# A change to a kernel

A Trainium2 kernel in raw Bass. Each change is traced through the code before it is run; then its result is given, and at the end why.

## The inputs

From the reference program:

~~~python
kernel_name = 'mk_gnn_preln_d4_gnn_r16_37f8c3'
~~~

The reference program's inputs, by name, type and shape:

~~~text
x: float32 [3125, 64]
src: int32 [103125]
dst: int32 [103125]
edge_attr_32: float32 [103125, 32]
edge_attr_64: float32 [103125, 64]
edge_weight: float32 [103125]
edge_weight_n2: float32 [103125]
L0_gnn_W: float32 [64, 64]
L0_gnn_b: float32 [64]
L0_gnn_deg_coeff: float32 [2]
L0_gnn_coeff_param: float32 [3]
L0_gnn_scale_param: float32 [1]
L1_gnn_We: float32 [32, 64]
L1_gnn_be: float32 [64]
L1_gnn_W1: float32 [64, 64]
L1_gnn_b1: float32 [64]
L1_gnn_W2: float32 [64, 64]
L1_gnn_b2: float32 [64]
L1_gnn_eps_gin: float32 []
L1_gnn_gamma: float32 [64]
L1_gnn_beta: float32 [64]
L2_gnn_node_ln_w: float32 [64]
L2_gnn_node_ln_b: float32 [64]
L2_gnn_node_W: float32 [32, 64]
L2_gnn_node_b: float32 [32]
L2_gnn_edge_ln_w: float32 [64]
L2_gnn_edge_ln_b: float32 [64]
L2_gnn_edge_W: float32 [32, 64]
L2_gnn_edge_b: float32 [32]
L2_gnn_red_ln_w: float32 [64]
L2_gnn_red_ln_b: float32 [64]
L2_gnn_red_W: float32 [64, 64]
L2_gnn_red_b: float32 [64]
L3_gnn_W_l: float32 [64, 384]
L3_gnn_W_r: float32 [64, 384]
L3_gnn_att: float32 [6, 64]
L3_gnn_bias: float32 [64]
~~~

## The kernel

This version passes the check below. Parts that the changes do not touch are left out, as marked.

~~~python
import numpy as np
from contextlib import ExitStack, contextmanager
import concourse.bass as bass
from concourse import mybir
F32 = mybir.dt.float32
I32 = mybir.dt.int32
F16 = mybir.dt.float16
BF16 = mybir.dt.bfloat16
ALU = mybir.AluOpType
ACT = mybir.ActivationFunctionType
AX = mybir.AxisListType.X
DVE = mybir.EngineType.DVE
SP = mybir.EngineType.SP
P = 128
N = 3125
E = 103125
D = 64
B = 8
ROWS = B * P
BATCHES = -(-E // (2 * ROWS)) * 2
TILES = BATCHES * B
PAIRS = BATCHES // 2
NB = -(-(N + P) // P)
NPAD = NB * P
PB = 2 * B
# ... lines 26 to 30 left out
H = 6
HP = H // 2
HALF = D // 2
# ... lines 34 to 36 left out
class Ctx:
    def __init__(self, nc, phase=""):
        self.nc, self.phase = nc, phase
        self.stack = ExitStack()
        self.used = []
    def sb(self, name, shape, dtype=F32):
        return self.stack.enter_context(self.nc.sbuf_tensor(self.phase + name, shape, dtype))
    def ps(self, name, shape, dtype=F32):
        return self.stack.enter_context(self.nc.psum_tensor(self.phase + name, shape, dtype))
    def sem(self, name):
        self.used.append(self.nc.alloc_semaphore(self.phase + name))
        return self.used[-1]
    def sems(self, *names):
        return [self.sem(n) for n in names]
    def __enter__(self):
        self.stack.__enter__()
        return self
    def __exit__(self, *a):
        if self.used and not a[0]:
            self.nc.clear_and_free_semaphores(self.used)
            self.nc.all_engine_barrier()
        return self.stack.__exit__(*a)
# ... lines 59 to 62 left out
        self.engine, self.sem, self.count = engine, sem, 0
# ... lines 64 to 87 left out
def wait_past(engine, sem, value):
    if not isinstance(value, int) or value > 0:
        engine.wait_ge(sem, value)
def over(ap, n):
    return ap.unsqueeze(2).to_broadcast([ap.shape[0], ap.shape[1], n])
def rows_over(ap, n):
    return ap.unsqueeze(1).to_broadcast([ap.shape[0], n, ap.shape[1]])
def tiles3(ap, a=B):
    return ap.rearrange("p (a b) -> p a b", a=a)
def setup(nc, k, ins):
    with Ctx(nc, "setup_") as c:
        loaded, chain_s, pool_s, act_s, z_ready, soft_ready, done, x_loaded = c.sems(
# ... lines 100 to 102 left out
        norm = Norm(c, k)
# ... lines 104 to 108 left out
        Wlr, tmp = c.sb("Wlr", [P, H * D]), c.sb("tmp", [P, H * D])
        Watt = c.sb("Watt", [P, H])
        loads = [
            (k.vectors[:, :], ins["vectors"].partition_broadcast(P)),
            (k.src_i[:, :], ins["src_t"]), (k.dst_i[:, :], ins["dst_t"]),
            (w1[:, :], ins["w_t"]), (w2[:, :], ins["w2_t"]),
            (base_i[:, :], ins["dst_t"][0:1, :].to_broadcast([P, TILES])),
            (k.W0[0:D, :], ins["W0"]), (k.W0[D:D + 1, :], ins["b0"]),
# ... lines 117 to 122 stand in the diff
            (Wlr[0:D, :], ins["Wl"]), (Wlr[D:P, :], ins["Wr"]),
        ]
        for j in range(HP):
# ... lines 126 to 128 left out
        with nc.Block() as block:
            @block.sync
            def _(sp):
                sp.dma_start(k.x[:, :, :], ins["x"].rearrange("(p b) d -> p b d", p=P)).then_inc(x_loaded, 16)
                for dst, src in loads[8:]:
                    sp.dma_start(dst, src).then_inc(loaded, 16)
# ... lines 135 to 143 left out
            def _(act):
                for dst, src in loads[:8]:
                    act.dma_start(dst, src).then_inc(loaded, 16)
# ... lines 147 to 151 left out
                act.activation(zc[:, :], zb[:, :], ACT.Exp, scale=-1.0).then_inc(act_s, 1)
                act.activation(small[:, 2:3], small[:, 1:2], ACT.Exp, scale=-1.0).then_inc(act_s, 1)
                act.activation(k.coeff_e[:, :], k.coeff_d[:, :], ACT.Exp).then_inc(act_s, 1)
                act.wait_ge(act_s, 5)
                act.activation(zb[:, :], zc[:, :], ACT.Ln, bias=1.0).then_inc(soft_ready, 1)
                act.activation(small[:, 3:4], small[:, 2:3], ACT.Ln, bias=1.0).then_inc(soft_ready, 1)
            @block.vector
            def _(dve):
# ... lines 160 to 195 left out
                                       ALU.mult))
                step(dve.tensor_scalar(k.w_pos[:, :], w1[:, :], k.coeff_s[:, 0:1], None, ALU.mult))
                step(dve.tensor_scalar(k.w_neg[:, :], w1[:, :], k.coeff_s[:, 1:2], None, ALU.mult))
# ... lines 199 to 204 stand in the diff
                att = k.att_z[:, :].rearrange("p (h f) -> p h f", h=H)
                step(dve.tensor_tensor(tmp[:, :], Wlr[:, :], k.att_row[:, :], ALU.mult))
                step(dve.tensor_reduce(Watt[:, :], tiles3(tmp[:, :], H), AX, ALU.add))
                step(dve.tensor_copy(Wz[:, :, 0:D], tiles3(Wlr[:, :], H)))
# ... lines 209 to 213 left out
        with nc.psum_tensor("fold", [P, 512], F32) as fold, nc.Block() as block:
            @block.tensor
            def _(pe):
# ... lines 217 to 222 stand in the diff
                          start=True, stop=True).then_inc(done, 1)
            @block.vector
            def _(dve):
# ... lines 226 to 231 stand in the diff
                    dve.tensor_scalar(k.rR[o:o + D, D:2 * D], own, -1.0 / D, None, ALU.add)
                dve.tensor_tensor(k.ec[:, :], fold[:, 128:128 + HALF], k.eb[:, :], ALU.add)
                dve.tensor_tensor(k.rc[:, :], fold[:, 192:192 + D], k.rb[:, :], ALU.add)
def block_columns(ap, b):
    return ap.rearrange("p (q b) -> p b q", b=NB)[:, b, :]
class Norm:
    def __init__(self, c, k):
        self.k = k
# ... lines 240 to 245 stand in the diff
        step(dve.tensor_reduce(s[:, 0, :], in_, AX, ALU.add))
        step(dve.scalar_tensor_tensor(out, over(s[:, 0, :], D), -1.0 / D, in_, ALU.mult, ALU.add))
        step(dve.tensor_tensor(tmp, out, out, ALU.mult))
        dve.tensor_reduce(s[:, 1, :], tmp, AX, ALU.add).then_inc(self.var_ready, 1)
        dve.wait_ge(self.std_ready, self.n_dve)
        step(dve.reciprocal(s[:, 3, :], s[:, 2, :]))
        if relu:
            step(dve.scalar_tensor_tensor(out, out, 0.0, over(s[:, 3, :], D), ALU.max, ALU.mult))
        else:
            step(dve.tensor_tensor(out, out, over(s[:, 3, :], D), ALU.mult))
    def act(self, act):
        self.n_act += 1
        act.wait_ge(self.var_ready, self.n_act)
        act.activation(self.stat[:, 2, :], self.stat[:, 1, :], ACT.Sqrt, bias=self.k.eps[:, :],
                       scale=1.0 / D).then_inc(self.std_ready, 1)
def transposed(pe, k, ps, src):
    for b in range(NB):
        last = pe.transpose(ps[0:D, b * P:(b + 1) * P], src[:, b, :], k.ident[:, :])
    return last
def node0(nc, k):
    with Ctx(nc, "node0_") as c:
        step_s, hT_ready, hTs_ready, wh_ready, nsq_ready, nrm_ready, row_ready, stored = c.sems(
# ... lines 268 to 270 left out
        hT = c.sb("h_t", [D + 1, NPAD])
        ps = c.ps("node_ps", [P, 4096])
        with nc.Block() as block:
            @block.scalar
            def _(act):
                act.wait_ge(nsq_ready, 1)
                act.activation(k.wh[:, :, D], nsq[:, :], ACT.Sqrt).then_inc(nrm_ready, 1)
            @block.vector
            def _(dve):
                step = Chain(dve, step_s)
                step(dve.memset(hT[D:D + 1, :], 1.0))
                dve.wait_ge(hT_ready, 1)
                dve.tensor_copy(hT[0:D, :], ps[0:D, 0:NPAD]).then_inc(hTs_ready, 1)
# ... lines 284 to 288 left out
            def _(pe):
                transposed(pe, k, ps, k.h).then_inc(hT_ready, 1)
# ... lines 291 to 296 left out
            def _(sp):
                sp.wait_ge(nrm_ready, 1)
                sp.dma_start(k.t_wh.rearrange("(p b) d -> p b d", p=P), k.wh[:, :, :]).then_inc(stored, 16)
                sp.wait_ge(stored, 16)
def node1(nc, k):
    with Ctx(nc, "node1_") as c:
        step_s, hb_ready, agg_ready, stored = c.sems(
            "dve_step", "hb_ready", "sums_in_psum", "table_stored")
        norm = Norm(c, k)
        agg = c.ps("sums_ps", [P, 2048])
        with nc.Block() as block:
# ... lines 308 to 314 left out
            def _(sp):
                sp.wait_ge(hb_ready, 1)
                sp.dma_start(k.t_h.rearrange("(p b) d -> p b d", p=P), k.t1[:, :, :]).then_inc(stored, 16)
                sp.wait_ge(stored, 16)
# ... lines 319 to 322 left out
            def _(dve):
                step = Chain(dve, step_s)
                dve.wait_ge(agg_ready, 1)
                step(dve.scalar_tensor_tensor(k.t1[:, :, :], k.wh[:, :, 0:D], k.coeff_s[:, 2:3],
                                              tiles3(agg[:, 0:NB * D], NB), ALU.mult, ALU.add))
                step(dve.tensor_tensor(k.x[:, :, :], k.x[:, :, :], k.t1[:, :, :], ALU.add))
# ... lines 329 to 429 stand in the diff
                sp.wait_ge(stored, 16)
def node3(nc, k):
    with Ctx(nc, "node3_") as c:
        step_s, a_ready, h_ready, stored = c.sems("dve_step", "sums_in_psum", "h_ready", "table_stored")
        norm = Norm(c, k)
        deg = c.sb("deg", [P, 2, NB])
        ps = c.ps("node_ps", [P, 8, 512])
        PER = 7
        with nc.Block() as block:
            @block.tensor
            def _(pe):
                pe.wait_ge(step_s, 1)
# ... lines 442 to 450 left out
            def _(dve):
# ... lines 452 to 454 left out
                for g in range(-(-NB // PER)):
                    b0, b1 = g * PER, min(NB, (g + 1) * PER)
# ... lines 457 to 463 left out
                dve.sem_inc(h_ready, 1)
            @block.sync
            def _(sp):
                sp.wait_ge(h_ready, 1)
                sp.dma_start(k.t_h3.rearrange("(p b) d -> p b d", p=P), k.h[:, :, :]).then_inc(stored, 16)
                sp.wait_ge(stored, 16)
def node4(nc, k, out):
    L = 1.0507009873554805
    A = 1.6732632423543772
    with Ctx(nc, "node4_") as c:
        step_s, one_summed, two_summed, oT_ready, copied, o_ready, m_ready, e_ready, x_ready, stored = c.sems(
            "dve_step", "summed_by_gpsimd", "summed_by_vector", "heads_t_in_psum", "heads_t_ready", "heads_in_psum", "negative_part_ready", "exp_ready", "x_ready", "out_stored")
        ps = c.ps("node_ps", [P, 4096])
        half = NPAD // 1024 * 512
        oT = k.accT2[0:D, 0:NPAD]
        def part(acc, j):
            return acc[:, j * NPAD:(j + 1) * NPAD]
        with nc.Block() as block:
# ... lines 482 to 505 left out
            def _(dve):
# ... lines 507 to 511 left out
                dve.tensor_copy(oT[:, half:NPAD], ps[0:D, half:NPAD]).then_inc(copied, 1)
# ... lines 513 to 515 left out
                dve.tensor_scalar(k.h[:, :, :], k.t1[:, :, :], 0.0, None, ALU.min).then_inc(m_ready, 1)
                step(dve.tensor_scalar(k.t1[:, :, :], k.t1[:, :, :], 0.0, L, ALU.max, ALU.mult))
                step(dve.tensor_tensor(k.x[:, :, :], k.x[:, :, :], k.t1[:, :, :], ALU.add))
                dve.wait_ge(e_ready, 1)
                step(dve.tensor_scalar(k.t2[:, :, :], k.t2[:, :, :], -1.0, L * A, ALU.add, ALU.mult))
                dve.tensor_tensor(k.x[:, :, :], k.x[:, :, :], k.t2[:, :, :], ALU.add).then_inc(x_ready, 1)
            @block.sync
            def _(sp):
                full = N // NB
                sp.wait_ge(x_ready, 1)
                sp.dma_start(out[0:full * NB, :].rearrange("(p b) d -> p b d", b=NB),
                             k.x[0:full, :, :]).then_inc(stored, 16)
                sp.dma_start(out[full * NB:N, :].rearrange("(p b) d -> p b d", p=1),
                             k.x[full:full + 1, 0:N - full * NB, :]).then_inc(stored, 16)
                sp.wait_ge(stored, 32)
class Gather:
    def __init__(self, c, k, table, slot, free):
        self.k, self.table, self.slot, self.free = k, table, slot, free
        self.idx = [c.sb(f"gather_idx{h}", [P, B], I32) for h in (0, 1)]
        self.gate = c.sem("pool_gate")
        self.idx_loaded = [c.sem(f"idx_loaded{h}") for h in (0, 1)]
        self.gathered = [c.sem(f"gathered{h}") for h in (0, 1)]
    def load(self, sp, t, h):
        wait_past(sp, self.gathered[h], B * 16 * t)
        sp.dma_start(self.idx[h][:, :], self.k.src_t[:, bass.ds(t * 2 * B + h * B, B)]
                     ).then_inc(self.idx_loaded[h], 16)
    def gather(self, nc, pool, t, h, kept=None):
        n = 2 * t + h + 1
        pool.wait_ge(self.idx_loaded[h], 16 * (t + 1))
        pool.wait_ge(self.free, n)
        if kept:
            wait_past(pool, kept[h], 16 * t)
        pool.sem_inc(self.gate, 1)
        for j in range(B):
# ... lines 550 to 557 stand in the diff
def window_starts(nc, k, engine, t, h):
    return nc.values_load_multi_w_load_instructions(
        k.dst_i[0:1, bass.ds(t * 2 * B + h * B, B)], [engine], min_val=0, max_val=N,
        skip_runtime_bounds_check_because="dst is a node's number, 0 to N - 1, or N in the padding")[1]
def onehot(dve, k, out, t, h, row):
    a = row.shape[1]
    own = k.dst_rel[:, bass.ds(t * 2 * B + h * B, B)].unsqueeze(2).unsqueeze(3)
    return dve.tensor_tensor(out.rearrange("p b (a w) -> p b a w", a=a), own.to_broadcast([P, B, a, P // a]),
                             row.unsqueeze(1).to_broadcast([P, B, a, P // a]), ALU.is_equal)
def edge0(nc, k):
# ... lines 568 to 573 left out
    with Ctx(nc, "edge0_") as c:
        idx = [c.sb(f"gather_idx{q}", [P, PB], I32) for q in (0, 1)]
# ... lines 576 to 580 left out
        col = [c.sb(f"src_col{q}", [P, PB]) for q in (0, 1)]
# ... lines 582 to 591 left out
        acc = c.ps("sums_ps", [P, 7, 512])
        idx_loaded = [c.sem(f"idx_loaded{q}") for q in (0, 1)]
        gathered = [c.sem(f"gathered{q}") for q in (0, 1)]
        rows_loaded = [c.sem(f"rows_loaded{h}") for h in (0, 1)]
# ... lines 596 to 613 left out
        with nc.Block() as block:
# ... lines 615 to 643 left out
            def _(pe):
# ... lines 645 to 654 left out
                def add_up(t, q, j):
# ... lines 656 to 662 left out
                    first = isinstance(t, int) and t == 0 and j == 0
# ... lines 664 to 682 left out
            def _(act):
                def rows(t, q, part):
                    a, b = PARTS[part]
                    act.wait_ge(wc_ready, 3 * t + part + 1)
                    wait_past(act, v_done, t - 1)
                    act.activation(wcs[q][:, a:b, :], parts_of(b - a), ACT.Copy).then_inc(wc_read, 1)
# ... lines 689 to 859 left out
def accumulate(nc, dve, k, ps, rows, t, h, n, added):
    for j, base in enumerate(window_starts(nc, k, DVE, t, h)):
        dve.wait_ge(added[j - 2], n if j != 1 else n + 1)
        acc = k.acc[j % 2][0:rows, bass.ds(base, P)]
        dve.tensor_tensor(acc, acc, ps[0:rows, j, :], ALU.add).then_inc(added[j], 1)
def edge1(nc, k):
    with Ctx(nc, "edge1_") as c:
# ... lines 867 to 876 left out
        ga = Gather(c, k, k.t_h, lambda h, j: g[h][:, j, :], m_ready)
        added = [c.sem(f"added{j}") for j in range(B)]
        cleared = c.sem("accumulators_cleared")
        row_ready = c.sem("columns_in_psum")
        with nc.Block() as block:
# ... lines 882 to 921 left out
            def _(act):
                act.sem_inc(msg_ready, 2)
                def body(t, last):
                    for h in (0, 1):
# ... lines 926 to 928 left out
                        act.activation(msg[h][:, :, :], m[h][:, :, :], ACT.Relu).then_inc(msg_ready, 1)
                pairs(act, body)
            @block.vector
            def _(dve):
                dve.sem_inc(added[B - 2], 1)
                dve.sem_inc(added[B - 1], 2)
                for acc in k.acc:
                    dve.memset(acc, 0.0).then_inc(cleared, 1)
# ... lines 937 to 939 left out
                dve.wait_ge(cleared, 2)
                def body(t, last):
                    for h in (0, 1):
                        n = 2 * t + h + 1
                        if not (last and h):
                            onehot(dve, k, oh[1 - h][:, :, :], t + h, 1 - h, row[:, :, :]).then_inc(oh_ready, 1)
# ... lines 946 to 954 stand in the diff
        catT = c.sb("cat_t", [P, B // 2, P])
        junk = c.sb("squares", [P, 2, B, D])
        st = c.sb("stat", [P, 6, B])
        he = c.sb("he_pre", [P, B, HALF])
        he2 = c.sb("he_pre2", [P, B, HALF])
        u, u2 = c.sb("u", [P, B, D]), c.sb("u2", [P, B, D])
        hep = c.ps("he_ps", [P, B, P])
        catTp = c.ps("cat_t_ps", [P, B // 2, P])
# ... lines 963 to 975 stand in the diff
        row, ec, rc = fixed[:, 0:P].unsqueeze(1), fixed[:, P:P + HALF], fixed[:, 2 * P:2 * P + D]
        with nc.Block() as block:
            @block.sync
# ... lines 979 to 992 stand in the diff
                    pe.wait_ge(ea_ready[h], 16 * tt)
                    for i in range(B // 2):
                        for a in (0, 1):
                            half = slice(a * D, (a + 1) * D)
                            mm = pe.matmul(hep[:, 4 * a + i, 0:HALF + D], ea[h][half, i, :], k.eR[half, :],
                                           start=True, stop=True)
                    mm.then_inc(hep_ready, 1)
# ... lines 1000 to 1005 left out
                pe.sem_inc(catTp_ready, 2)
                edge_part(0, 1)
                pe.wait_ge(ones_ready, 1)
                def body(t, first, last):
                    for h in (0, 1):
                        n = 2 * t + h + 1
                        pe.wait_ge(ga.gathered[h], B * 16 * (t + 1))
                        pe.wait_ge(cat_ready, n)
# ... lines 1014 to 1016 left out
                        mm.then_inc(catTp_ready, 1)
                        if not (last and h):
                            edge_part(1 - h, t + 1 + h)
                        pe.wait_ge(catT_ready, n)
# ... lines 1021 to 1027 left out
                        mm.then_inc(rp_ready, 1)
# ... lines 1029 to 1036 left out
            def _(act):
                def root(ps, q, n, sq, ready):
# ... lines 1039 to 1043 left out
                    act.activation(st[:, 3 * q + 1, :], st[:, 3 * q, :], ACT.Sqrt, bias=k.eps[:, :],
                                   scale=1.0 / D).then_inc(ready, 1)
# ... lines 1046 to 1059 left out
            def _(dve):
# ... lines 1061 to 1068 left out
                def edge_row(n, h):
# ... lines 1070 to 1078 left out
                    for a in (0, 1):
                        part = he2[:, 4 * a:4 * a + 4, :]
# ... lines 1081 to 1129 left out
        kept = [c.sem(f"rows_kept{h}") for h in (0, 1)]
        stored = [c.sem(f"scores_stored{h}") for h in (0, 1)]
# ... lines 1132 to 1135 left out
        ga = Gather(c, k, k.t_h3, lambda h, j: g[h][:, j, :], hcTp_ready)
# ... lines 1137 to 1139 left out
                def load(t, h):
                    n = 2 * t + h + 1
                    sp.wait_ge(hcTp_ready, n)
                    sp.wait_ge(oht_ready, n)
                    sp.dma_start(drow[h][:, :], k.dst_row[bass.ds(2 * t + h, 1), :].to_broadcast([P, ROWS])
                                 ).then_inc(rows_ready[h], 16)
                    for j, base in enumerate(window_starts(nc, k, SP, t, h)):
                        sp.dma_start(win[h][:, j, :], k.t_h3[bass.ds(base, P), :]
                                     ).then_inc(win_ready[h], 16)
# ... lines 1149 to 1172 left out
                def turn(n, h, tt):
                    pe.wait_ge(hcT_ready, n)
                    pe.wait_ge(oht_ready, n + 2)
                    pe.wait_ge(win_ready[h], B * 16 * tt)
                    pe.wait_ge(ga.gathered[h], B * 16 * tt)
                    for j in range(B):
                        cols = slice(j * P, (j + 1) * P)
                        pe.matmul(hcTp[D:P, cols], win[h][:, j, :], oht[h][:, cols], start=True, stop=True)
                        mm = pe.matmul(hcTp[0:D, cols], g[h][:, j, :], k.ident[:, :], start=True, stop=True)
                    mm.then_inc(hcTp_ready, 1)
# ... lines 1183 to 1287 left out
def softmax(nc, k):
    Q = P
# ... lines 1290 to 1297 left out
        src = c.sb("src", [Q, TILES], I32)
        loop = c.sb("loop", [Q, 1, TILES])
# ... lines 1300 to 1305 left out
        loaded, step_s, edge_ready, edgeT_ready, carryT_ready, carry_ready, m_ready, p_ready, a_ready, stored = c.sems(
            "loaded", "dve_step", "edge_ready", "edge_t_ready", "carry_t_ready", "carry_ready",
            "shifted_ready", "exp_ready", "alpha_ready", "alpha_stored")
        ps = c.ps("carry_ps", [P, 512])
# ... lines 1310 to 1400 left out
def edge3b(nc, k):
    POOL_T, ACT_T = range(0, 5), range(5, 8)
    with Ctx(nc, "edge3b_") as c:
# ... lines 1404 to 1409 left out
        sums = [c.ps(f"sums_ps{i}", [P, HP, P]) for i in range(4)]
# ... lines 1411 to 1420 left out
        def weigh(engine, h, tiles):
            a, b = tiles[0], tiles[-1] + 1
            rows = st[h][:, a:b, :].unsqueeze(2).to_broadcast([P, b - a, H, D])
            weights = al[h][:, :, a:b].rearrange("p h b -> p b h").unsqueeze(3).to_broadcast([P, b - a, H, D])
            return engine.tensor_tensor(hp[h][:, a:b, :, :], rows, weights, ALU.mult)
        with nc.Block() as block:
            @block.sync
            def _(sp):
                def body(t, last):
                    for h in (0, 1):
                        n = 2 * t + h + 1
                        at = bass.ds(2 * t + h, 1)
# ... lines 1433 to 1452 left out
            def _(act):
                act.sem_inc(hp_act, 2)
                def body(t, last):
                    for h in (0, 1):
# ... lines 1457 to 1460 left out
                        for j in ACT_T:
                            for a in range(H):
                                w = act.activation(hp[h][:, j, a, :], st[h][:, j, :], ACT.Copy,
                                                   scale=al[h][:, a, j:j + 1])
# ... lines 1465 to 1494 left out
            def _(dve):
# ... lines 1496 to 1510 left out
                def body(t, last):
                    for h in (0, 1):
# ... lines 1513 to 1515 left out
                        for j, base in enumerate(window_starts(nc, k, DVE, t, h)):
                            dve.wait_ge(summed[j], n + 2 if j == B - 1 else n)
                            dve.wait_ge(added[j - 2], n + starts[j - 2] - (j < 2))
                            acc = acc3[j % 2][:, :, bass.ds(base, P)]
                            dve.tensor_tensor(acc, acc, sums[j % 4][:, :, :], ALU.add).then_inc(added[j], 1)
                pairs(dve, body)
def build(nc, ins, out):
# ... lines 1523 to 1526 left out
    k.t_hn = dram("table_hn", (NPAD, HALF))
    k.t_h3 = dram("table_h3", (NPAD, D))
    k.kept = dram("kept_rows", (BATCHES, P, B * D))
# ... lines 1530 to 1533 left out
    with Ctx(nc) as c:
        k.x = c.sb("x", [P, NB, D])
        k.h = c.sb("h", [P, NB, D])
        k.t1 = c.sb("t1", [P, NB, D])
        k.wh = c.sb("wh", [P, NB, WH])
        k.local = c.sb("local", [P, NB, D])
# ... lines 1540 to 1546 left out
        k.ident = c.sb("ident", [P, P])
        k.row0 = c.sb("row0", [P, P])
        k.stacked = c.sb("stacked", [P, D])
        k.col0 = c.sb("col0", [P, 1])
        k.tiny = c.sb("tiny", [P, 1])
# ... lines 1552 to 1561 stand in the diff
        k.coeff_s = c.sb("coeff_s", [P, 3])
        k.eps1 = c.sb("eps1", [P, 1])
        k.We = c.sb("We", [32, D])
        k.W1 = c.sb("W1", [D, D])
# ... lines 1566 to 1571 stand in the diff
        k.rlw = c.sb("rlw", [D, 1])
        k.rlb = c.sb("rlb", [D, 1])
        k.rW = c.sb("rW", [D + 1, D])
# ... lines 1575 to 1580 left out
        k.rR = c.sb("rR", [P, 2 * D])
        k.ec = c.sb("ec", [P, HALF])
        k.rc = c.sb("rc", [P, D])
# ... lines 1584 to 1593 left out
        with Ctx(nc, "layers_") as layers:
            k.accT = layers.sb("accT", [P, HP * NPAD])
            k.hT = k.accT[0:D + 1, NPAD:2 * NPAD]
# ... lines 1597 to 1604 stand in the diff
                k.accT2 = layer.sb("accT2", [P, HP * NPAD])
                softmax(nc, k)
                edge3b(nc, k)
                node4(nc, k, out)
def kernel(x, src, dst, edge_attr_32, edge_attr_64, edge_weight, edge_weight_n2, L0_gnn_W, L0_gnn_b,
# ... lines 1610 to 1616 left out
    def padded(a, rows, fill=0):
# ... lines 1618 to 1633 left out
    def col(a):
        return np.ascontiguousarray(np.asarray(a).reshape(-1, 1))
# ... lines 1636 to 1638 left out
    arrays = {
# ... lines 1640 to 1643 left out
        "w_t": by_tile(edge_weight), "w2_t": by_tile(edge_weight_n2),
        "ea32": by_batch_t(edge_attr_32), "ea64": by_half_batch_t(edge_attr_64),
        "W0": L0_gnn_W, "b0": row(L0_gnn_b),
# ... lines 1647 to 1652 stand in the diff
        "rWT": np.asarray(L2_gnn_red_W).T, "rb": row(L2_gnn_red_b),
# ... lines 1654 to 1661 stand in the diff
    ins = {name[3:]: nc.dram_tensor(name, a.shape, mybir.dt.from_np(a.dtype), kind="ExternalInput").ap()
           for name, a in arrays.items()}
    out = nc.dram_tensor("out", (N, D), F32, kind="ExternalOutput").ap()
    build(nc, ins, out)
    return _run(nc, [arrays], core_ids=[0]).results[0]["out"]
~~~

## The check

Each version is built for the chip and then run in the instruction-level simulator with its race detector on. The run must end, and the outputs must be finite and agree with the reference within bounds. A version can fail by a data race, a semaphore race, a deadlock, NaN or inf, wrong values, a read of memory that it has not written, or a refusal by the build. The simulator fills memory that was never written with NaN and refuses most reads of bytes that still belong to an earlier tile.

## Change 1, to the kernel above

~~~diff
--- before.py
+++ after.py
@@ -117,6 +117,7 @@
             (k.We[:, :], ins["We"]), (k.W1[:, :], ins["W1"]), (k.b1[:, :], ins["b1"]),
             (k.W2[0:D, :], ins["W2"]), (k.W2[D:D + 1, :], ins["b2"]),
             (k.nW[0:D, :], ins["nWT"]), (k.nW[D:D + 1, :], ins["nb"]),
+            (k.nlw[:, :], ins["nlw"]), (k.nlb[:, :], ins["nlb"]),
             (k.elw[:, :], ins["elw"]), (k.elb[:, :], ins["elb"]), (k.eW[:, :], ins["eWT"]),
             (k.rlw[:, :], ins["rlw"]), (k.rlb[:, :], ins["rlb"]),
             (k.rW[0:D, :], ins["rWT"]), (k.rW[D:D + 1, :], ins["rb"]),
@@ -199,6 +200,9 @@
                 step(dve.tensor_scalar(k.src_f[:, :], k.src_f[:, :], float(-MID), None, ALU.add))
                 step(dve.tensor_scalar(k.eWw[:, :], k.eW[:, :], k.elw[:, :], None, ALU.mult))
                 step(dve.tensor_scalar(k.rWw[:, :], k.rW[0:D, :], k.rlw[:, :], None, ALU.mult))
+                step(dve.tensor_scalar(k.nWw[:, :], k.nW[0:D, :], k.nlw[:, :], None, ALU.mult))
+                step(dve.memset(k.nlb_col[D:D + 1, :], 1.0))
+                step(dve.tensor_copy(k.nlb_col[0:D, :], k.nlb[:, 0:1].to_broadcast([D, P])))
                 step(dve.tensor_copy(k.elb_col[:, :], k.elb[:, 0:1].to_broadcast([D, P])))
                 step(dve.tensor_copy(k.rlb_col[:, :], k.rlb[:, 0:1].to_broadcast([D, P])))
                 Wz = k.Wz[:, :].rearrange("p (h f) -> p h f", h=H)
@@ -217,6 +221,8 @@
                 for o in (0, D):
                     pe.matmul(fold[o:o + D, 0:HALF], k.center[:, :], k.eWw[:, :], start=True, stop=True)
                     pe.matmul(fold[o:o + D, 64:64 + D], k.center[:, :], k.rWw[:, :], start=True, stop=True)
+                pe.matmul(fold[0:D, 256:256 + HALF], k.center[:, :], k.nWw[:, :], start=True, stop=True)
+                pe.matmul(fold[:, 320:320 + HALF], k.nlb_col[:, :], k.nW[:, :], start=True, stop=True)
                 pe.matmul(fold[:, 128:128 + HALF], k.elb_col[:, :], k.eW[:, :],
                           start=True, stop=True)
                 pe.matmul(fold[:, 192:192 + D], k.rlb_col[:, :], k.rW[0:D, :],
@@ -226,6 +232,8 @@
                 dve.wait_ge(done, 1)
                 dve.tensor_copy(k.eR[:, 0:HALF], fold[:, 0:HALF])
                 dve.tensor_copy(k.rR[:, 0:D], fold[:, 64:64 + D])
+                dve.tensor_copy(k.nWc[:, :], fold[0:D, 256:256 + HALF])
+                dve.tensor_copy(k.nc[:, :], fold[:, 320:320 + HALF])
                 for o in (0, D):
                     own = k.ident[o:o + D, o:o + D]
                     dve.tensor_scalar(k.eR[o:o + D, HALF:HALF + D], own, -1.0 / D, None, ALU.add)
@@ -240,6 +248,15 @@
         self.var_ready, self.std_ready = c.sems("variance_ready", "std_ready")
         self.stat = c.sb("stat", [P, 4, NB])
         self.n_dve = self.n_act = 0
+    def centered(self, dve, step, out, in_, tmp):
+        s = self.stat
+        self.n_dve += 1
+        step(dve.scalar_tensor_tensor(out, over(s[:, 0, :], D), -1.0 / D, in_, ALU.mult, ALU.add))
+        step(dve.tensor_tensor(tmp, out, out, ALU.mult))
+        dve.tensor_reduce(s[:, 1, :], tmp, AX, ALU.add).then_inc(self.var_ready, 1)
+    def inverse(self, dve, step):
+        dve.wait_ge(self.std_ready, self.n_dve)
+        step(dve.reciprocal(self.stat[:, 3, :], self.stat[:, 2, :]))
     def dve(self, dve, step, out, in_, tmp, relu=False):
         s, k = self.stat, self.k
         self.n_dve += 1
@@ -329,101 +346,167 @@
                 norm.dve(dve, step, k.h[:, :, :], k.x[:, :, :], k.t1[:, :, :], relu=True)
                 dve.tensor_tensor(k.t1[:, :, :], k.h[:, :, :], rows_over(k.be[:, :], NB),
                                   ALU.add).then_inc(hb_ready, 1)
-def node2(nc, k):
+def node2(nc, k, ga):
     with Ctx(nc, "node2_") as c:
-        (step_s, hT_ready, gin_ready, m1_ready, r_ready, m2_ready, h_ready, zT_ready, zTs_ready,
-         n_ready, l_ready, lT_ready, lTs_ready, e_ready, hn_ready, stored) = c.sems(
-            "dve_step", "hT_in_psum", "gin_ready", "mlp1_in_psum", "mlp1_ready", "mlp2_in_psum",
-            "node_norm_ready", "zT_in_psum", "zT_ready", "hn_in_psum", "local_norm_ready",
-            "localT_in_psum", "localT_ready", "local_in_psum", "hn_ready", "table_stored")
+        (step_s, hT_ready, gin_ready, ones_ready, m1_ready, r_ready, m2_ready, copied, leaky, h_ready, zT_ready,
+         zTs_ready, n_ready, hn_ready, lT_ready, lTs_ready, e_ready, stored, cleared) = c.sems(
+            "dve_step", "hT_in_psum", "gin_ready", "ones_ready", "mlp1_in_psum", "mlp1_ready", "mlp2_in_psum",
+            "mlp2_ready", "leaky_ready", "h_ready", "zT_in_psum", "zT_ready", "hn_in_psum", "hn_ready",
+            "localT_in_psum", "localT_ready", "local_in_psum", "table_stored", "accumulators_cleared")
         norm = Norm(c, k)
         ps = c.ps("node_ps", [P, 4096])
-        chunks = [(o, min(512, NPAD - o)) for o in range(0, NPAD, 512)]
+        chunks = [range(b, min(NB, b + 4)) for b in range(0, NB, 4)]
+        banks = [range(b, min(NB, b + 8)) for b in range(0, NB, 8)]
+        parts = [range(0, 12), range(12, NB)]
+        def cols(blocks):
+            return slice(blocks[0] * P, (blocks[-1] + 1) * P)
+        def rows(blocks):
+            return slice(blocks[0], blocks[-1] + 1)
+        m2 = tiles3(ps[:, 0:NB * D], NB)
         with nc.Block() as block:
             @block.tensor
             def _(pe):
-                transposed(pe, k, ps, k.h).then_inc(hT_ready, 1)
-                pe.wait_ge(gin_ready, 1)
-                for o, w in chunks:
-                    last = pe.matmul(ps[0:D, o:o + w], k.W1[:, :], k.acc[1][0:D, o:o + w],
-                                     start=True, stop=True)
-                last.then_inc(m1_ready, 1)
-                pe.wait_ge(r_ready, 1)
-                for b in range(NB):
-                    last = pe.matmul(ps[:, b * D:(b + 1) * D], k.hT[:, b * P:(b + 1) * P],
-                                     k.W2[:, :], start=True, stop=True)
-                last.then_inc(m2_ready, 1)
-                pe.wait_ge(h_ready, 1)
-                transposed(pe, k, ps, k.t2).then_inc(zT_ready, 1)
-                pe.wait_ge(zTs_ready, 1)
-                for b in range(NB):
-                    last = pe.matmul(ps[:, b * D:b * D + HALF], k.hT[:, b * P:(b + 1) * P],
-                                     k.nW[:, :], start=True, stop=True)
-                last.then_inc(n_ready, 1)
-                pe.wait_ge(l_ready, 1)
-                transposed(pe, k, ps, k.t2).then_inc(lT_ready, 1)
-                pe.wait_ge(lTs_ready, 1)
-                for b in range(NB):
-                    last = pe.matmul(ps[:, b * D:(b + 1) * D], k.hT[:, b * P:(b + 1) * P],
-                                     k.rW[:, :], start=True, stop=True)
+                def turn(src, width, blocks, ready):
+                    for b in blocks:
+                        last = pe.transpose(ps[0:width, b * P:(b + 1) * P], src[:, b, 0:width], k.ident[:, :])
+                    last.then_inc(ready, 1)
+                def apply(weights, depth, width, blocks):
+                    for b in blocks:
+                        last = pe.matmul(ps[:, b * D:b * D + width], k.hT[0:depth, b * P:(b + 1) * P], weights,
+                                         start=True, stop=True)
+                    return last
+                def first(g):
+                    pe.wait_ge(gin_ready, g + 1)
+                    pe.matmul(ps[0:D, cols(chunks[g])], k.W1[:, :], k.acc[1][0:D, cols(chunks[g])],
+                              start=True, stop=True).then_inc(m1_ready, 1)
+                def second(g):
+                    pe.wait_ge(r_ready, g + 1)
+                    last = apply(k.W2[:, :], D + 1, D, chunks[g])
+                    if g % 2 or g == len(chunks) - 1:
+                        last.then_inc(m2_ready, 1)
+                for blocks in chunks:
+                    turn(k.h, D, blocks, hT_ready)
+                first(0)
+                pe.wait_ge(ones_ready, 1)
+                for g in range(1, len(chunks)):
+                    first(g)
+                    second(g - 1)
+                second(len(chunks) - 1)
+                pe.wait_ge(copied, len(banks))
+                for blocks in chunks:
+                    pe.wait_ge(h_ready, 1 if blocks[-1] in parts[0] else 2)
+                    turn(k.h, D, blocks, zT_ready)
+                for g, blocks in enumerate(chunks):
+                    pe.wait_ge(zTs_ready, g + 1)
+                    last = apply(k.nWc[:, :], D, HALF, blocks)
+                    if g % 2 or g == len(chunks) - 1:
+                        last.then_inc(n_ready, 1)
+                pe.wait_ge(hn_ready, 1)
+                for blocks in chunks:
+                    turn(k.wh, HALF, blocks, lT_ready)
+                for g, blocks in enumerate(chunks):
+                    pe.wait_ge(lTs_ready, g + 1)
+                    last = apply(k.rR[0:HALF, 0:D], HALF, D, blocks)
                 last.then_inc(e_ready, 1)
             @block.gpsimd
             def _(pool):
-                pool.wait_ge(gin_ready, 1)
-                nc.gpsimd.memset(k.acc[0], 0.0)
-                pool.wait_ge(lT_ready, 1)
-                nc.gpsimd.memset(k.acc[1], 0.0)
+                nc.gpsimd.memset(k.hT[D:D + 1, :], 1.0).then_inc(ones_ready, 1)
+                pool.wait_ge(ones_ready, 1)
+                nc.gpsimd.memset(k.wh[:, :, HALF:D], 0.0).then_inc(ones_ready, 1)
+                pool.wait_ge(ones_ready, 2)
+                pool.wait_ge(gin_ready, len(chunks))
+                nc.gpsimd.memset(k.acc[0], 0.0).then_inc(cleared, 1)
+                pool.wait_ge(m1_ready, len(chunks))
+                pool.wait_ge(cleared, 1)
+                nc.gpsimd.memset(k.acc[1], 0.0).then_inc(cleared, 1)
+                pool.wait_ge(cleared, 2)
+                pool.wait_ge(stored, 16)
+                for h in (0, 1):
+                    ga.first(nc, pool, h)
             @block.scalar
             def _(act):
-                act.wait_ge(m1_ready, 1)
-                act.activation(k.hT[0:D, :], ps[0:D, 0:NPAD], ACT.Relu, bias=k.b1[:, :]).then_inc(r_ready, 1)
-                for _ in range(4):
-                    norm.act(act)
+                def relu(g):
+                    act.wait_ge(m1_ready, g + 1)
+                    act.activation(k.hT[0:D, cols(chunks[g])], ps[0:D, cols(chunks[g])], ACT.Relu,
+                                   bias=k.b1[:, :]).then_inc(r_ready, 1)
+                def copy(i):
+                    act.wait_ge(m2_ready, i + 1)
+                    act.activation(k.t1[:, rows(banks[i]), :], m2[:, rows(banks[i]), :], ACT.Copy).then_inc(copied, 1)
+                relu(0)
+                for g in range(1, len(chunks)):
+                    relu(g)
+                    if g > 1 and not g % 2:
+                        copy(g // 2 - 1)
+                for i in range((len(chunks) - 1) // 2, len(banks)):
+                    copy(i)
+                norm.act(act)
+                norm.act(act)
+                for g, blocks in enumerate(chunks):
+                    act.wait_ge(zT_ready, g + 1)
+                    act.activation(k.hT[0:D, cols(blocks)], ps[0:D, cols(blocks)], ACT.Copy).then_inc(zTs_ready, 1)
+                norm.act(act)
+                for g, blocks in enumerate(chunks):
+                    act.wait_ge(lT_ready, g + 1)
+                    act.activation(k.hT[0:HALF, cols(blocks)], ps[0:HALF, cols(blocks)], ACT.Copy).then_inc(lTs_ready, 1)
+                norm.act(act)
             @block.vector
             def _(dve):
                 step = Chain(dve, step_s)
-                dve.memset(k.hT[D:D + 1, :], 1.0)
+                s = norm.stat
                 step(dve.tensor_scalar(k.eps1[:, :], k.eps_gin[:, :], 1.0, None, ALU.add))
                 step(dve.tensor_tensor(k.acc[0][0:D, :], k.acc[0][0:D, :], k.acc[1][0:D, :], ALU.add))
-                dve.wait_ge(hT_ready, 1)
-                dve.scalar_tensor_tensor(k.acc[1][0:D, :].rearrange("p (b q) -> p b q", b=NB),
-                                         ps[0:D, 0:NPAD].rearrange("p (b q) -> p b q", b=NB), k.eps1[0:D, :],
-                                         k.acc[0][0:D, :].rearrange("p (q b) -> p b q", b=NB),
-                                         ALU.mult, ALU.add).then_inc(gin_ready, 1)
-                dve.wait_ge(m2_ready, 1)
-                m2 = tiles3(ps[:, 0:NB * D], NB)
-                step(dve.tensor_copy(k.t1[:, :, :], m2))
-                step(dve.scalar_tensor_tensor(k.t1[:, :, :], k.t1[:, :, :], 0.2, k.t1[:, :, :],
-                                              ALU.mult, ALU.max))
-                norm.dve(dve, step, k.t2[:, :, :], k.t1[:, :, :], k.h[:, :, :])
+                sums = k.acc[0][0:D, :].rearrange("p (q b) -> p b q", b=NB)
+                own = ps[0:D, 0:NPAD].rearrange("p (b q) -> p b q", b=NB)
+                gin = k.acc[1][0:D, :].rearrange("p (b q) -> p b q", b=NB)
+                for g, blocks in enumerate(chunks):
+                    dve.wait_ge(hT_ready, g + 1)
+                    dve.scalar_tensor_tensor(gin[:, rows(blocks), :], own[:, rows(blocks), :], k.eps1[0:D, :],
+                                             sums[:, rows(blocks), :], ALU.mult, ALU.add).then_inc(gin_ready, 1)
+                step(dve.tensor_tensor(k.x[:, :, :], k.x[:, :, :], rows_over(k.beta[:, :], NB), ALU.add))
+                for i, bank in enumerate(banks):
+                    t = k.t1[:, rows(bank), :]
+                    dve.wait_ge(copied, i + 1)
+                    dve.scalar_tensor_tensor(t, t, 0.2, t, ALU.mult, ALU.max).then_inc(leaky, 1)
+                    dve.wait_ge(leaky, i + 1)
+                    mean = dve.tensor_reduce(s[:, 0, rows(bank)], t, AX, ALU.add)
+                step(mean)
+                norm.centered(dve, step, k.t2[:, :, :], k.t1[:, :, :], k.h[:, :, :])
                 step(dve.tensor_tensor(k.t2[:, :, :], k.t2[:, :, :], rows_over(k.gamma[:, :], NB), ALU.mult))
-                step(dve.tensor_tensor(k.t2[:, :, :], k.t2[:, :, :], rows_over(k.beta[:, :], NB), ALU.add))
+                norm.inverse(dve, step)
+                step(dve.tensor_tensor(k.t2[:, :, :], k.t2[:, :, :], over(s[:, 3, :], D), ALU.mult))
                 step(dve.tensor_tensor(k.x[:, :, :], k.x[:, :, :], k.t2[:, :, :], ALU.add))
-                norm.dve(dve, step, k.h[:, :, :], k.x[:, :, :], k.t1[:, :, :], relu=True)
-                norm.dve(dve, step, k.t2[:, :, :], k.h[:, :, :], k.t1[:, :, :])
-                step(dve.tensor_tensor(k.t2[:, :, :], k.t2[:, :, :], rows_over(k.nlw[:, :], NB), ALU.mult))
-                dve.tensor_tensor(k.t2[:, :, :], k.t2[:, :, :], rows_over(k.nlb[:, :], NB),
-                                  ALU.add).then_inc(h_ready, 1)
-                dve.wait_ge(zT_ready, 1)
-                dve.tensor_copy(k.hT[0:D, :], ps[0:D, 0:NPAD]).then_inc(zTs_ready, 1)
-                dve.wait_ge(n_ready, 1)
-                step(dve.memset(k.wh[:, :, HALF:D], 0.0))
-                step(dve.tensor_copy(k.wh[:, :, 0:HALF], m2[:, :, 0:HALF]))
-                dve.scalar_tensor_tensor(k.wh[:, :, 0:HALF], k.wh[:, :, 0:HALF], 0.01,
-                                         k.wh[:, :, 0:HALF], ALU.mult, ALU.max).then_inc(hn_ready, 1)
+                step(dve.tensor_reduce(s[:, 0, :], k.x[:, :, :], AX, ALU.add))
+                norm.centered(dve, step, k.h[:, :, :], k.x[:, :, :], k.t1[:, :, :])
+                norm.inverse(dve, step)
+                for part in parts:
+                    at = k.h[:, rows(part), :]
+                    dve.scalar_tensor_tensor(at, at, 0.0, over(s[:, 3, rows(part)], D), ALU.max,
+                                             ALU.mult).then_inc(h_ready, 1)
+                dve.wait_ge(h_ready, 2)
+                step(dve.tensor_reduce(s[:, 0, :], k.h[:, :, :], AX, ALU.add))
+                norm.centered(dve, step, k.t2[:, :, :], k.h[:, :, :], k.t1[:, :, :])
+                norm.inverse(dve, step)
+                for i, bank in enumerate(banks):
+                    at = k.wh[:, rows(bank), 0:HALF]
+                    dve.wait_ge(n_ready, i + 1)
+                    step(dve.tensor_tensor(at, m2[:, rows(bank), 0:HALF], over(s[:, 3, rows(bank)], HALF), ALU.mult))
+                hn = k.wh[:, :, 0:HALF]
+                step(dve.tensor_tensor(hn, hn, rows_over(k.nc[:, :], NB), ALU.add))
+                dve.wait_ge(ones_ready, 2)
+                dve.scalar_tensor_tensor(hn, hn, 0.01, hn, ALU.mult, ALU.max).then_inc(hn_ready, 1)
                 dve.wait_ge(hn_ready, 1)
-                norm.dve(dve, step, k.t2[:, :, :], k.wh[:, :, 0:D], k.t1[:, :, :])
-                step(dve.tensor_tensor(k.t2[:, :, :], k.t2[:, :, :], rows_over(k.rlw_row[:, :], NB), ALU.mult))
-                dve.tensor_tensor(k.t2[:, :, :], k.t2[:, :, :], rows_over(k.rlb_row[:, :], NB),
-                                  ALU.add).then_inc(l_ready, 1)
-                dve.wait_ge(lT_ready, 1)
-                dve.tensor_copy(k.hT[0:D, :], ps[0:D, 0:NPAD]).then_inc(lTs_ready, 1)
+                step(dve.tensor_reduce(s[:, 0, :], k.wh[:, :, 0:D], AX, ALU.add))
+                norm.centered(dve, step, k.t2[:, :, :], k.wh[:, :, 0:D], k.t1[:, :, :])
+                norm.inverse(dve, step)
                 dve.wait_ge(e_ready, 1)
-                step(dve.tensor_copy(k.t1[:, :, :], m2))
-                step(dve.scalar_tensor_tensor(k.local[:, :, :], k.t1[:, :, :], 0.01, k.t1[:, :, :],
+                step(dve.tensor_tensor(k.local[:, :, :], m2, over(s[:, 3, :], D), ALU.mult))
+                step(dve.tensor_tensor(k.local[:, :, :], k.local[:, :, :], rows_over(k.rc[:, :], NB), ALU.add))
+                step(dve.scalar_tensor_tensor(k.local[:, :, :], k.local[:, :, :], 0.01, k.local[:, :, :],
                                               ALU.mult, ALU.max))
             @block.sync
             def _(sp):
+                for h in (0, 1):
+                    ga.load(sp, 0, h)
                 sp.wait_ge(hn_ready, 1)
                 sp.dma_start(k.t_hn.rearrange("(p b) d -> p b d", p=P),
                              k.wh[:, :, 0:HALF]).then_inc(stored, 16)
@@ -550,8 +633,16 @@
             nc.gpsimd.indirect_dma_start(
                 self.slot(h, j), None, self.table[:, :],
                 bass.IndirectOffsetOnAxis(ap=self.idx[h][:, j:j + 1], axis=0)).then_inc(self.gathered[h], 16)
-    def loop(self, nc, pool, kept=None):
+    def first(self, nc, pool, h):
+        pool.wait_ge(self.idx_loaded[h], 16)
+        for j in range(B):
+            nc.gpsimd.indirect_dma_start(
+                self.slot(h, j), None, self.table[:, :],
+                bass.IndirectOffsetOnAxis(ap=self.idx[h][:, j:j + 1], axis=0)).then_inc(self.gathered[h], 16)
+    def loop(self, nc, pool, kept=None, begun=False):
         def body(t, last):
+            if begun and isinstance(t, int) and t == 0:
+                return
             self.gather(nc, pool, t, 0, kept)
             self.gather(nc, pool, t, 1, kept)
         pairs(pool, body)
@@ -946,9 +1037,8 @@
                         dve.wait_ge(sums_ready, n + 2)
                         accumulate(nc, dve, k, sp_[h], D, t, h, n, added)
                 pairs(dve, body)
-def edge2(nc, k):
+def edge2(nc, k, cat, ga, catTp_ready):
     with Ctx(nc, "edge2_") as c:
-        cat = [c.sb(f"cat{h}", [P, B // 2, 2, D]) for h in (0, 1)]
         ea = [c.sb(f"edge_attr{h}", [P, B // 2, P]) for h in (0, 1)]
         oh = [c.sb(f"onehot{h}", [P, B, P]) for h in (0, 1)]
         msg = [c.sb(f"msg{h}", [P, B, D + 1]) for h in (0, 1)]
@@ -963,13 +1053,12 @@
         rp = c.ps("msg_ps", [P, B, P])
         sums = c.ps("sums_ps", [D + 1, B, P])
         ea_ready = [c.sem(f"edge_attr_loaded{h}") for h in (0, 1)]
-        (hep_ready, sq1, std1_ready, inv1, he_sc, he_b, cat_ready, catTp_ready, catT_ready, rp_ready,
+        (hep_ready, sq1, std1_ready, inv1, he_sc, he_b, cat_ready, catT_ready, rp_ready,
          sq2, std2_ready, inv2, u_sc, u_b, oh_ready, msg_ready, sums_ready, ones_ready) = c.sems(
             "he_in_psum", "squares1_done", "std1_ready", "inverse1_done", "he_scaled", "he_shifted",
-            "cat_ready", "cat_t_in_psum", "cat_t_ready", "msg_in_psum", "squares2_done", "std2_ready",
+            "cat_ready", "cat_t_ready", "msg_in_psum", "squares2_done", "std2_ready",
             "inverse2_done", "msg_scaled", "msg_shifted", "onehot_ready", "msg_ready", "sums_in_psum",
             "ones_ready")
-        ga = Gather(c, k, k.t_hn, lambda h, j: cat[h][:, j % 4, j // 4, 0:HALF], catTp_ready)
         added = [c.sem(f"added{j}") for j in range(B)]
         row_ready = c.sem("columns_in_psum")
         fixed = c.ps("constants_ps", [P, 512])
@@ -979,14 +1068,15 @@
             def _(sp):
                 def body(t, last):
                     for h in (0, 1):
-                        ga.load(sp, t, h)
+                        if not (isinstance(t, int) and t == 0):
+                            ga.load(sp, t, h)
                         wait_past(sp, hep_ready, 2 * t + h - 1)
                         sp.dma_start(ea[h][:, :, :].rearrange("p i e -> p (i e)"), k.ea64[bass.ds(2 * t + h, 1)].rearrange("a f e -> (a f) e")
                                      ).then_inc(ea_ready[h], 16)
                 pairs(sp, body)
             @block.gpsimd
             def _(pool):
-                ga.loop(nc, pool)
+                ga.loop(nc, pool, begun=True)
             @block.tensor
             def _(pe):
                 def edge_part(h, tt):
@@ -1552,10 +1642,9 @@
         k.eps = c.sb("eps", [P, 1])
         k.center = c.sb("center", [D, D])
         k.W0 = c.sb("W0", [D + 1, D])
-        widths = [2, 3, 1, 1, D, HALF, D, D, D, D, D, D, D, D, H * D]
+        widths = [2, 3, 1, 1, D, HALF, D, D, D, D, H * D]
         k.vectors = c.sb("vectors", [P, sum(widths)])
-        (k.deg_coeff, k.coeff, k.scale, k.eps_gin, k.be, k.eb, k.gamma, k.beta, k.nlw, k.nlb,
-         k.rlw_row, k.rlb_row, k.rb, k.bias3, k.att_row) = (
+        (k.deg_coeff, k.coeff, k.scale, k.eps_gin, k.be, k.eb, k.gamma, k.beta, k.rb, k.bias3, k.att_row) = (
             k.vectors[:, sum(widths[:i]):sum(widths[:i + 1])] for i in range(len(widths)))
         k.coeff_d = c.sb("coeff_d", [P, 3])
         k.coeff_e = c.sb("coeff_e", [P, 3])
@@ -1566,6 +1655,12 @@
         k.b1 = c.sb("b1", [D, 1])
         k.W2 = c.sb("W2", [D + 1, D])
         k.nW = c.sb("nW", [D + 1, HALF])
+        k.nlw = c.sb("nlw", [D, 1])
+        k.nlb = c.sb("nlb", [D, 1])
+        k.nWw = c.sb("nWw", [D, HALF])
+        k.nWc = c.sb("nWc", [D, HALF])
+        k.nc = c.sb("nc", [P, HALF])
+        k.nlb_col = c.sb("nlb_col", [D + 1, P])
         k.elw = c.sb("elw", [D, 1])
         k.elb = c.sb("elb", [D, 1])
         k.eW = c.sb("eW", [D, HALF])
@@ -1597,8 +1692,12 @@
             k.acc = [k.accT[0:D + 1, 0:NPAD], k.accT[0:D + 1, 2 * NPAD:3 * NPAD]]
             k.t2 = k.accT[:, 2 * NPAD:2 * NPAD + NB * D].rearrange("p (b d) -> p b d", b=NB)
             edge1(nc, k)
-            node2(nc, k)
-            edge2(nc, k)
+            with Ctx(nc, "table2_") as shared:
+                cat = [shared.sb(f"cat{h}", [P, B // 2, 2, D]) for h in (0, 1)]
+                turned = shared.sem("cat_t_in_psum")
+                ga = Gather(shared, k, k.t_hn, lambda h, j: cat[h][:, j % 4, j // 4, 0:HALF], turned)
+                node2(nc, k, ga)
+                edge2(nc, k, cat, ga, turned)
             node3(nc, k)
             edge3a(nc, k)
             with Ctx(nc, "layer3_") as layer:
@@ -1647,6 +1746,7 @@
         "We": L1_gnn_We, "W1": L1_gnn_W1, "b1": col(L1_gnn_b1),
         "W2": L1_gnn_W2, "b2": row(L1_gnn_b2),
         "nWT": np.asarray(L2_gnn_node_W).T, "nb": row(L2_gnn_node_b),
+        "nlw": col(L2_gnn_node_ln_w), "nlb": col(L2_gnn_node_ln_b),
         "elw": col(L2_gnn_edge_ln_w), "elb": col(L2_gnn_edge_ln_b),
         "eWT": np.asarray(L2_gnn_edge_W).T,
         "rlw": col(L2_gnn_red_ln_w), "rlb": col(L2_gnn_red_ln_b),
@@ -1654,8 +1754,7 @@
         "Wl": L3_gnn_W_l, "Wr": L3_gnn_W_r,
         "vectors": np.concatenate([vec(v) for v in (
             L0_gnn_deg_coeff, L0_gnn_coeff_param, L0_gnn_scale_param, L1_gnn_eps_gin, L1_gnn_be,
-            L2_gnn_edge_b, L1_gnn_gamma, L1_gnn_beta, L2_gnn_node_ln_w, L2_gnn_node_ln_b,
-            L2_gnn_red_ln_w, L2_gnn_red_ln_b, L2_gnn_red_b, L3_gnn_bias, L3_gnn_att)]),
+            L2_gnn_edge_b, L1_gnn_gamma, L1_gnn_beta, L2_gnn_red_b, L3_gnn_bias, L3_gnn_att)]),
     }
     nc = _bacc.Bacc("TRN2", target_bir_lowering=False, num_devices=1)
     arrays = {f"in_{name}": np.ascontiguousarray(a) for name, a in arrays.items()}
~~~

### Trace

1. The hunks in order.
- `loads` gains `k.nlw` and `k.nlb`, from semaphore `loaded`.
- The setup DVE builds `nWw` [64,32] and `nlb_col` [65,128].
- The setup PE adds two matmuls into `fold` columns 256:288 and 320:352.
- The setup DVE copies them to `nWc` and `nc`.
- `Norm` gains `centered` and `inverse`.
- `node2` is rewritten over all five engines with chunked waits. Its Pool part memsets `hT` row 64, `wh[:, :, 32:64]`, `acc[0]` and `acc[1]`, then starts gathers.
- `Gather` gains `first` and `begun`.
- `edge2` receives `cat`, `ga` and `catTp_ready`.
- `vectors` loses four 64-wide fields, and seven small tensors appear.
- A shared `Ctx` surrounds `node2` and `edge2`, and the host arrays follow.

2. Constants: NB = ceil(3253/128) = 26 and NPAD = 3328. `chunks` has 7 entries, the last holding blocks 24 and 25. `banks` has 4 entries, the last again 24 and 25. `parts` is 0..11 and 12..25. Four blocks of 128 columns make 512 fp32, one PSUM bank, and eight blocks of 64 also make one.

3. Setup. Are the new operands legal? `nlb_col` is 65 partitions by 128 and `nW` is 65 by 32, so the contraction matches. `memset(k.nlb_col[D:D + 1, :], 1.0)` starts at partition 64. The fold matmuls are single `start=True, stop=True` writes to columns no other printed group touches, and the Trainium skill's PSUM page says `first_mm` clears bits, not data, so earlier results survive. `nWw` and `nlb_col` are built in the preceding `Block`. The DVE copies follow `dve.wait_ge(done, 1)`, whose increment sits on the last matmul. The waits on `loaded` lie in left-out lines, so the new count is not decided here.

4. Algebra. `nWc` is center times (nlw * nW), so z @ nWc folds centering and the weight, and `nc` holds nlb @ nW plus nb. The multiplication by 1/std happens after the matmul, by row. The local layer uses `rR[0:32, 0:64]` and `rc` likewise; hn is zero in columns 32:64. This agrees with the removed form.

5. `node2` front half in PSUM. PE transposes chunk g into bank g; DVE waits `hT_ready` g+1 and reads it; `first(g)` waits `gin_ready` g+1 and rewrites bank g. `second(g-1)` writes bank (g-1)//2 after `r_ready` g. For g = 1 that is bank 0 while ACT may read bank 1. For g = 3, chunk 2 goes to bank 1, already read by relu(1). For g = 6, chunk 5 goes to bank 2 while ACT reads bank 6. `m2_ready` rises after chunks 1, 3, 5 and 6, reaching 4. `copy(0)` is placed after relu(2) and needs `second(1)`, which needs relu(1) and `first(2)`; no cycle there. `copy(1)` needs relu(3), `copy(2)` relu(5), `copy(3)` relu(6). All precede.

6. Back half in PSUM. PE waits `copied` 4 before the next transposes. `apply` of chunk g writes bank g//2 only after `zTs_ready` g+1, so ACT has finished banks 0..g. `n_ready` rises at g = 1, 3, 5, 6, and DVE reads bank i at i+1 while PE has moved to bank i+1. `hn_ready` is raised after the last of DVE's `m2` reads under `n_ready`, and PE waits for it before the `wh` transposes. The ACT order of three norm roots and two copy series matches the order in which DVE needs `std_ready`: var 1, 2, zT, var 3, lT, var 4. No deadlock shows.

7. Pool memsets of `hT` and `wh`. Row 64 of `hT` is disjoint from ACT's 0:64 writes, and PE waits `ones_ready` 1 before `second`. The `wh` zeros are covered by `dve.wait_ge(ones_ready, 2)` before hn_ready, and the earlier DVE writes touch columns 0:32 only. `acc[0]` is last read by the gin operations, and `pool.wait_ge(gin_ready, len(chunks))` waits for all seven.

8. `acc[1]`. The removed wait was `pool.wait_ge(lT_ready, 1)`, after the last transpose of `k.t2`. Now there are `pool.wait_ge(m1_ready, len(chunks))` and `cleared` 1. PE's reads of gin end with m1, so they are closed. Does anything else use those bytes? `k.acc[1]` is `accT[0:65, 6656:9984]` and `k.t2` is `accT[:, 6656:6656 + 1664]`. They share partitions 0..64 and columns 6656..8319; that definition is unchanged context immediately before `edge1`.

9. Following `t2`. DVE, after `copied` 4 and the mean, runs `norm.centered(dve, step, k.t2[:, :, :], k.t1[:, :, :], k.h[:, :, :])`, then multiplies t2 by gamma and by 1/std, and adds it to `x`. Two later `centered` calls write t2 again, for z and for hn. Does DVE wait for the clear? Its waits are `hT_ready`, `copied`, `leaky`, `std_ready`, `h_ready`, `n_ready`, `ones_ready` 2, `hn_ready`, `e_ready` and its own chain. `cleared` is waited on by Pool alone. `ones_ready` 2 is raised before either accumulator memset. In the other direction, Pool waits for nothing from DVE later than gin 7; `stored` comes only after the second memset.

10. So Pool's write of `acc[1]` and DVE's writes and reads of `t2` have no path between them. Pool first clears 3328 columns of `acc[0]`, then 3328 of `acc[1]`, while DVE proceeds through the leaky steps to t2, so the overlap is quite reachable. If the memset falls after the t2 write, `x` receives zeros. If it falls before, the last `centered` leaves hn deviations in `acc[1]` columns 0..1663. The removed placement supplied zeros after t2's last use; edge2's opening DVE lines are left out, so whether they clear again is unseen.

11. Gathers. `first` waits for the index load and Pool waits `stored` 16, so the table is written. `cat` is outside `node2`'s context, so its bytes are distinct. `begun` skips t = 0 and `ga.load` skips it as well; the total on `gathered[h]` stays 128 for the first trip. The gate loses two increments; no printed wait uses it.

12. Space: `vectors` drops 1024 bytes per partition; the additions are 128 + 128 + 128 + 512 + 4 + 4 = 904. `cat` moves 4096 bytes into `node2`'s lifetime. Growth is small.

13. Weighing. The unordered Pool memset against DVE's `t2` is present on every schedule as a missing edge, and is met inside `node2`, before any output comparison. Wrong values would be the later consequence. The forecast is a data race on the bytes shared by `k.acc[1]` and `k.t2`.

Verdict before the run: it fails with a data race (chance of passing: 4 in 100).

### Result

The version failed with a data race.

~~~text
RaceCondition: Single-core race (core 0)
WRITE(layers_accT) without proper synchronization with prior op WRITE(layers_accT) which is Pool instruction #1645, but this WRITE is only synchronized with Pool instructions through #1642.
Prior Instruction I-5118 :  PL Memset wait:S[node2_accumulators_cleared]>=1 out=[dt.float32@layers_accT_set+6656:[[9984, 65], [1, 3328]]] mode=Const constant=0  update:S[node2_accumulators_cleared]++1
Current Instruction I-5270 : DVE TensorScalarPtr wait:S[node2_dve_step]>=4 out=[dt.float32@layers_accT_set+6656:[[9984, 128], [1, 1664]]] in=[dt.float32@node2_stat_set:[[104, 128], [1, 26], [0, 64]], -0.015625, dt.float32@t1_set:[[1664, 128], [1, 1664]]] op0=AluOpType.mult reverse0=False op1=AluOpType.add reverse1=False apply_transpose=False is_tensor_scalar_addr=False is_scalar_tensor_tensor=True is_tensor_tensor_scan=False negate_second_output=False  update:S[node2_dve_step]++1
~~~

## Trying a fix

Steps 8 to 10 found it: I-5118 is the Pool memset of `k.acc[1]` (+6656, 65 partitions, 3328 columns); I-5270 is DVE's first `centered` write of `k.t2` (+6656, 128 partitions, 1664 columns). Pool must wait for the fourth `centered`, the last user of `t2`.

~~~diff
--- before.py
+++ after.py
@@ -418,4 +418,5 @@
                 nc.gpsimd.memset(k.acc[0], 0.0).then_inc(cleared, 1)
                 pool.wait_ge(m1_ready, len(chunks))
+                pool.wait_ge(norm.var_ready, 4)
                 pool.wait_ge(cleared, 1)
                 nc.gpsimd.memset(k.acc[1], 0.0).then_inc(cleared, 1)
~~~

The fourth `var_ready` increment follows the square that last reads `t2`, so the clear comes after all four uses and still leaves zeros. The old `lT_ready` wait would now be too early, since the fourth `centered` follows `hn_ready`. DVE needs only `ones_ready` 2 from Pool before it, so no cycle arises. Faults hidden so far, in the early gathers or in left-out lines of `edge2`, are the remaining risk. Chance of passing: 80 in 100.

The patched version passed the check.

The run confirms that this one wait clears the reported race and that no second fault appears in the check; the patched version was not run on a chip. It cures the fault. It gives up the overlap of the `k.acc[1]` clear with the normalisations, and the gathers behind it wait too. "All four uses" is loose to the point of false: three `centered` calls write `t2`, and the second writes `k.h`.

## Why change 1 failed

The rule that decides the case is that bytes reached through two views by two engines need a semaphore path between the accesses when at least one of the accesses is a write. It comes from the message and from the Trainium skill's architecture page, which calls unsynchronised access by independent engines a real hazard. Before the change, `pool.wait_ge(lT_ready, 1)` supplied that path, since PE raised it after the last transpose of `k.t2`. A chip would be exposed: the adds to `x` could take zeros, or deviations stay in the accumulator. Not run.

The trace in hindsight. The forecast of a data race was right. Steps 8 to 10 decided it. Two counts in the trace are false, though neither bears on the verdict. Step 1 says seven small tensors appear, but the diff adds six: `nlw`, `nlb`, `nWw`, `nWc`, `nc` and `nlb_col`. Step 6 says three norm roots, but ACT calls `norm.act(act)` four times, as the order listed in that step shows. Step 3 left the `loaded` count open and step 10 the start of edge2's DVE code, both on left-out lines. The patched version keeps the setup, the PSUM schedule, the folded algebra and the early start of the gathers in `node2`, so the check accepts those, the `loaded` count included. Whether edge2 clears the accumulators again stays unseen.

To carry over. When a memset moves to an earlier point or wait, list every view of the same buffer, here `k.acc[1]` and `k.t2`, and check that a path orders each conflicting access before or after the clear, that no data still needed is cleared, and that no later write undoes a clear whose zeros are needed.
